# A change to a kernel

A Trainium2 kernel in raw Bass. Each change is traced through the code before it is run; then its result is given, and at the end why.

## The inputs

From the reference program:

~~~python
kernel_name = 'mk_gnn_ffn_d1_gnn_r32_b0f516'
~~~

The reference program's inputs, by name, type and shape:

~~~text
x: float32 [3125, 256]
src: int32 [53125]
dst: int32 [53125]
L0_gnn_Wq: float32 [256, 256]
L0_gnn_bq: float32 [256]
L0_gnn_Wk: float32 [256, 256]
L0_gnn_bk: float32 [256]
L0_gnn_Wv: float32 [256, 256]
L0_gnn_bv: float32 [256]
L0_gnn_Wskip: float32 [256, 256]
L0_gnn_bskip: float32 [256]
L0_gnn_ln1_g: float32 [256]
L0_gnn_ln1_b: float32 [256]
L0_gnn_W1: float32 [256, 1024]
L0_gnn_b1: float32 [1024]
L0_gnn_W2: float32 [1024, 256]
L0_gnn_b2: float32 [256]
L0_gnn_ln2_g: float32 [256]
L0_gnn_ln2_b: float32 [256]
L0_ffn_Wr: float32 [256, 8]
L0_ffn_br: float32 [8]
L0_ffn_W1: float32 [8, 256, 256]
L0_ffn_b1: float32 [8, 256]
L0_ffn_g1: float32 [8, 256]
L0_ffn_be1: float32 [8, 256]
L0_ffn_m1: float32 [8, 256]
L0_ffn_v1: float32 [8, 256]
L0_ffn_W2: float32 [8, 256, 256]
L0_ffn_b2: float32 [8, 256]
L0_ffn_g2: float32 [8, 256]
L0_ffn_be2: float32 [8, 256]
L0_ffn_m2: float32 [8, 256]
L0_ffn_v2: float32 [8, 256]
L0_ffn_Wo: float32 [8, 256, 256]
L0_ffn_bo: float32 [8, 256]
~~~

## The kernel

This version passes the check below. Parts that the changes do not touch are left out, as marked.

~~~python
from contextlib import ExitStack
import concourse.bass as bass
from concourse import mybir
F32 = mybir.dt.float32
BF16 = mybir.dt.bfloat16
F32R = mybir.dt.float32r
I32 = mybir.dt.int32
ALU = mybir.AluOpType
ACT = mybir.ActivationFunctionType
AX = mybir.AxisListType
P = 128
N, HID, E = 3125, 256, 53125
H, D = 4, 64
FF = 4 * HID
NB, BP = 25, 128
# ... lines 16 to 19 left out
LT = 2
# ... lines 21 to 24 left out
CP = 8
C = STEPS // CP
SG, SP_ = 2, STEPS // 2
W = LT * CP
CR = 4
RING = CR * CP
R = H * W
# ... lines 32 to 34 left out
NEG = -1.0e30
# ... lines 36 to 62 left out
SCALE = float(D) ** -0.5
def held(eng, turn):
    eng.sem_inc(turn, 1)
def project(nc, ctx, io, keep):
    c = ExitStack()
    with c:
        def sb(name, shape, dt=F32):
            return c.enter_context(nc.sbuf_tensor(name, shape, dt))
        def pb(name, shape):
            return c.enter_context(nc.psum_tensor(name, shape, F32))
        def sem(name):
            return ctx.enter_context(nc.semaphore(name))
# ... lines 75 to 94 left out
        before = sb("before", [TP, TG, NB])
# ... lines 96 to 122 left out
        s_st, s_mv, s_ve, s_rs = sem("s_st"), sem("s_mv"), sem("s_ve"), sem("s_rs")
# ... lines 124 to 129 left out
        ident, iotaF, iotaP, one = keep["ident"], keep["iotaF"], keep["iotaP"], keep["one"]
# ... lines 131 to 148 left out
        def _(sp):
# ... lines 150 to 166 left out
            with nc.allow_non_contiguous_dma(reason="one word per edge tile"):
# ... lines 168 to 181 left out
        def _(pool):
# ... lines 183 to 195 left out
            def roots(k):
                a, b = SGRP[k]
                pool.wait_ge(s_mv, b)
# ... lines 199 to 209 left out
            for g in range(SG):
                nc.gpsimd.indirect_dma_start(
                    out=grec[:, g, :], out_offset=None, in_=io["rec"],
                    in_offset=bass.IndirectOffsetOnAxis(ap=tidx[:, g:g + 1], axis=0)).then_inc(s_grec, 16)
# ... lines 214 to 221 left out
        def _(act):
# ... lines 223 to 226 left out
            def part(t):
                act.wait_ge(s_tr, t + 1)
                nc.scalar.activation(acc[:, t, 0:HID], psT[t % 2][:, 0:HID], ACT.Copy).then_inc(s_xt, 1)
            for t in range(NB):
# ... lines 231 to 240 left out
                if t == AT_PLACES:
                    act.wait_ge(s_tabpe, 3)
                    nc.scalar.activation(by_step(keep["srcI"][:, :]), as_made(psX[0], P), ACT.Copy).then_inc(s_srcI, 1)
                    nc.scalar.activation(by_step(keep["startN"][:, :]), as_made(psX[2], P), ACT.Copy)
                if AT_ENDS < t <= AT_ENDS + H:
# ... lines 246 to 249 left out
                    for l in range(LT):
                        nc.scalar.activation(keep["fwd"][:, :, h, 1 + l:W + 1:LT],
                                             psX[3][0:1, l * STEPS:(l + 1) * STEPS].rearrange("p (c j) -> p c j", c=C), ACT.Copy)
# ... lines 253 to 308 left out
        def _(dve):
            dve.wait_ge(s_iota, 2)
            nc.vector.tensor_copy(iotaP[:, :], iop[:, :]).then_inc(s_const, 1)
            nc.vector.tensor_copy(iotaF[:, :], iof[:, :]).then_inc(s_const, 1)
            nc.vector.memset(ones[:, :], 1.0).then_inc(s_const, 1)
            dve.wait_ge(s_const, 3)
            nc.vector.tensor_scalar(ident[:, :], iotaF[:, :], iotaP[:, 0:1], None, ALU.is_equal).then_inc(s_const, 1)
            def stats(t):
                nc.vector.bn_stats(st[:, t, :], xs[:, t, :]).then_inc(s_st, 1)
            def aggregate(t):
                dve.wait_ge(s_st, t + 1)
                nc.vector.bn_aggr(mv[:, t, :], st[:, t, :]).then_inc(s_mv, 1)
# ... lines 321 to 361 left out
                dve.wait_ge(s_const, 7)
                nc.vector.tensor_tensor(first[:, :], psX[0][0:NB, 0:1], iotaP[0:NB, :], ALU.add).then_inc(s_begun, 1)
                dve.wait_ge(s_begun, 1)
                nc.vector.tensor_scalar(begun[:, :], ioSf[:, :], first[:, 0:1], None, ALU.is_ge).then_inc(s_begun, 1)
            def tiles():
                dve.wait_ge(s_tabpe, 2)
                nc.vector.tensor_scalar(bs[:, :], psX[1][0:SP_, 0:SG], -1.0, None, ALU.add).then_inc(s_tile, 1)
                nc.vector.tensor_scalar(keep["brow"][:, :], psX[2][0:1, 0:STEPS], -1.0, None, ALU.add)
                dve.wait_ge(s_tile, 1)
                nc.vector.tensor_tensor(tidx[:, :], ioGf[:, :], bs[:, :], ALU.subtract).then_inc(s_tile, 1)
                nc.vector.tensor_scalar(bm[:, :], bs[:, :], -float(BP), None, ALU.mult).then_inc(s_tile, 1)
                nc.vector.memset(n0row[:, :], NEG)
                nc.vector.memset(one[:, :], 1.0)
            def query_rows():
                dve.wait_ge(s_wqs, 32)
                for k in range(KC):
                    a = HID + k * P
                    nc.vector.tensor_tensor(wqs[:, k, a:a + P], wqs[:, k, a:a + P], ident[:, :], ALU.add)
                dve.wait_ge(s_bqs, 64)
                nc.vector.tensor_copy(bqs[:, :], bqf[:, :]).then_inc(s_const, 1)
                nc.vector.tensor_copy(onesr[:, :], ones[:, 0:1].broadcast_to([P, P]))
                dve.wait_ge(s_const, 8)
                nc.vector.tensor_tensor(bqs[32:33, :], bqf[32:33, :], bqs[32:33, :], ALU.subtract)
            def relative():
                dve.wait_ge(s_grec, 16 * SG)
                dve.wait_ge(s_tile, 3)
                for g in range(SG):
                    nc.vector.tensor_scalar(drel[:, g, :], grec[:, g, TL:2 * TL], bm[:, g:g + 1], None, ALU.add).then_inc(s_rel, 1)
                for l in range(LT):
                    at = 2 * TL + l * P
                    nc.vector.tensor_reduce(mins[:, 0, l, :], grec[:, :, at:at + P], AX.X, ALU.min).then_inc(s_mins, 1)
                    nc.vector.tensor_reduce(mins[:, 1, l, :], grec[:, :, at + 1:at + P], AX.X, ALU.min).then_inc(s_mins, 1)
                    nc.vector.tensor_copy(mins[:, 2, l, :], grec[:, :, at]).then_inc(s_mins, 1)
                dve.wait_ge(s_rel, 2)
                nc.vector.tensor_copy(drelb[:, :, :], drel[:, :, :]).then_inc(s_rel, 1)
                nc.vector.memset(keep["fwd"][:, :, :, 0:1], NEG).then_inc(s_edge, 1)
                nc.vector.memset(keep["bwd"][:, :, :, 0:1], NEG).then_inc(s_edge, 1)
            def places():
                dve.wait_ge(s_tabpe, 3)
                nc.vector.tensor_copy(by_step(keep["dstR"][:, :]), as_made(psX[1], P)).then_inc(s_dstR, 1)
                nc.vector.tensor_scalar(by_step(v1[:, :]), as_made(psX[1], P), 0.0, NEG, ALU.is_lt, ALU.mult).then_inc(s_dstR, 1)
                nc.vector.tensor_scalar(by_step(v2[:, :]), as_made(psX[1], P), BP - 1.0, NEG, ALU.is_gt, ALU.mult).then_inc(s_dstR, 1)
            def ends():
                dve.wait_ge(s_tabpe, 4)
                dve.wait_ge(s_edge, 2)
                nc.vector.tensor_copy(by_step(n0row[:, 0:LT * STEPS]), as_made(psX[1], 1)).then_inc(s_edge, 1)
                nc.vector.tensor_copy(by_step(pbrow[:, :]), as_made(psX[0], 1)).then_inc(s_edge, 1)
                dve.wait_ge(s_dstR, 3)
                nc.vector.tensor_tensor(keep["valN"][:, :], v1[:, :], v2[:, :], ALU.add)
            nxt = n0row[:, 1:LT * STEPS + 1].rearrange("p (c w) -> p c w", w=W)
            pasts = pbrow[:, :].rearrange("p (c w) -> p c w", w=W)
            def backward(h):
                if h == 0:
                    dve.wait_ge(s_edge, 4)
                    nc.vector.tensor_copy(keep["nxt"][:, :, :], nxt)
                nc.vector.tensor_tensor(keep["bwd"][:, :, h, 1:W + 1], pasts[:, :, ::-1], nxt[:, :, ::-1], ALU.add)
            arrived(0)
            for t in range(4):
                stats(t)
            for t in range(4):
                aggregate(t)
            norm(0)
            norm(1)
            dve.wait_ge(s_bkv, 32)
            dve.wait_ge(s_pad, 2)
            for t in range(NB):
                early = [4, 5, 6, 7] if t == 0 else [t + 7] if t + 7 < NB else []
                if t + 2 < 4:
                    norm(t + 2)
                for n in early:
                    arrived(n)
                    stats(n)
                if 4 <= t + 2 < NB:
                    norm(t + 2)
                for n in early:
                    aggregate(n)
                rows(t)
                for p, work in ((AT_RECORDS, records), (AT_FIRSTS, firsts), (AT_INDEX, tiles), (9, query_rows), (AT_RELATIVE, relative),
                                (AT_PLACES, places), (AT_ENDS, ends)):
                    if t == p:
# ... lines 442 to 450 stand in the diff
    c = ExitStack()
    with c:
        def sb(name, shape, dt=F32):
            return c.enter_context(nc.sbuf_tensor(name, shape, dt))
        def pb(name, shape):
            return c.enter_context(nc.psum_tensor(name, shape, F32))
        def sem(name):
            return ctx.enter_context(nc.semaphore(name))
        ident, iotaF, iotaP, one = keep["ident"], keep["iotaF"], keep["iotaP"], keep["one"]
        q3, acc, brow = keep["q3"], keep["acc"], keep["brow"]
        wqs, bqs, onesr = keep["wqs"], keep["bqs"], keep["onesr"]
        s_kvo, s_drel = keep["s_kvo"], keep["s_drel"]
        dstR, valN = keep["dstR"], keep["valN"]
        ring = sb("ring", [P, W, CR + 1, HALFW])
        idx = sb("idx", [P, 2, W], I32)
        stc = sb("stc", [P, 2, H, W])
# ... lines 467 to 473 stand in the diff
        dif = sb("dif", [P, H, W])
        nrow = sb("nrow", [R, P])
        F1 = sb("F1", [R, P])
# ... lines 477 to 484 stand in the diff
        inh = sb("inh", [1, H, W])
        fd = sb("fd", [1, H])
        fm = sb("fm", [1, H])
        fx = sb("fx", [1, H])
        fac = sb("fac", [BP, H])
        qst = sb("qst", [BP, 2, 2 * HID])
        psQ = [pb(f"psQ{b}", [P, 512]) for b in range(NQ)]
        psA = [pb(f"psA{b}", [P, 512]) for b in range(NA)]
        psM = pb("psM", [P, 512])
        psR = pb("psR", [P, 512])
        tails = psR[0:1, 0:H * (W + 1)].rearrange("p (h w) -> p h w", h=H)
        heads = psR[0:1, 256:256 + H * (W + 1)].rearrange("p (h w) -> p h w", h=H)
        GM = 264
        s_set = sem("s_set")
        s_idx, s_stc = sem("s_idx"), sem("s_stc")
        s_kv = [sem(f"s_kv{k}") for k in range(CP)]
        s_bc = [sem(f"s_bc{b}") for b in range(2)]
        s_oht, s_noh = sem("s_oht"), sem("s_noh")
# ... lines 503 to 508 stand in the diff
        s_qres, s_zero = sem("s_qres"), sem("s_zero")
        s_reso = [sem(f"s_reso{b}") for b in range(2)]
        s_w1, s_row, s_hvd, s_res = sem("t_w1"), sem("t_row"), sem("t_hvd"), sem("t_res")
        keep.update(s_w1=s_w1, s_row=s_row, s_hvd=s_hvd, s_res=s_res)
        res_v = io["res"].rearrange("(t p) d -> p t d", p=BP)
        drel_row = io["drel"].rearrange("s l -> (s l)")
        block = c.enter_context(nc.Block())
        def walk(at):
            for place in range(STEPS + ADD_LAG):
                at(place // RING, place % RING, place < RING)
        def live(i, j, fresh, lag=0):
            return 0 <= RING * i + j - lag < STEPS
        def staged(i, j, fresh):
            return live(i, j - j % CP, fresh, CP)
        def onehot(b, k):
            if b < STEPS - NO:
                return oh[:, b % RING % NO, k, :]
            n = b - (STEPS - NO)
            return prod[:, n // 2, (n % 2) * LT * BP + k * BP:(n % 2) * LT * BP + (k + 1) * BP]
        def shared(i, j):
            return RING * i + j >= STEPS
        @block.sync
        def _(sp):
            def fetch(cc, par, fresh):
                if not fresh:
                    sp.wait_ge(s_qe, CP * (cc - 1))
                    sp.wait_ge(s_noh, cc - 1)
                sp.dma_start(ohT[par][:, :], drel_row[bass.ds(cc * (W * P), W * P)].partition_broadcast(BP)
                             ).then_inc(s_bc[par], 16)
            def store(t):
                sp.wait_ge(s_qres, t + 1)
                sp.dma_start(res_v[:, t, :], qst[:, t % 2, HID:2 * HID]).then_inc(s_reso[t % 2], 16)
            sp.wait_ge(s_drel, 16)
            fetch(0, 0, True)
            fetch(1, 1, True)
            for t in range(QEARLY + CP):
                store(t)
            fetch(2, 0, False)
            for t in range(QEARLY + CP, NB):
                store(t)
            fetch(3, 1, False)
            sp.wait_ge(s_qp, NB)
            for b in range(2):
                sp.wait_ge(s_reso[b], 16 * len(range(b, NB, 2)))
            sp.dma_start(wqs[:, :, :].rearrange("p k (t d) -> p (k t) d", d=HID)[:, 0:CH[0], :], res_v[:, 0:CH[0], :]).then_inc(s_res, 16)
            sp.dma_start(keep["gf"][:, :, :].rearrange("p (k q) n -> p k (q n)", k=KC),
                         io["L0_gnn_W1"].rearrange("(k p) n -> p k n", p=P)).then_inc(s_w1, 16)
            for n, a in (("g1b", "ln1_g"), ("be1", "ln1_b")):
                sp.dma_start(keep[n][:, :], io["L0_gnn_" + a].partition_broadcast(BP)).then_inc(s_row, 16)
            sp.dma_start(keep["b2f"][0:2, :], io["L0_gnn_b2"].partition_broadcast(2)).then_inc(s_row, 16)
            sp.dma_start(keep["b1r"][:, :], io["L0_gnn_b1"].rearrange("(c p) -> c p", p=P)).then_inc(s_row, 16)
            sp.dma_start(io["roots"].rearrange("l (q b) -> q l b", b=16), keep["vf"][:, :, :]).then_inc(s_hvd, 16)
            for cc in range(CR, C):
                fetch(cc, cc % 2, False)
            for b in range(2):
                sp.wait_ge(s_reso[b], 16 * len(range(b, NB, 2)))
        @block.gpsimd
        def _(pool):
            def at(i, j, fresh):
                if not live(i, j, fresh):
                    return
                step = RING * i + j
                cc, par = CR * i + j // CP, j // CP % 2
                if j % CP == 0:
                    pool.wait_ge(s_idx, cc + 1)
                if fresh and j == 0:
                    for b in range(KVB):
                        pool.wait_ge(s_kvo[b], 16 * len(range(b, NB, KVB)))
                if not (fresh and j < CP):
                    pool.wait_ge(s_prod, step - CP + 1)
                if not (fresh and j < RING - CP):
                    pool.wait_ge(s_agg, step - (RING - CP) + 1)
                for k in range(LT):
                    nc.gpsimd.indirect_dma_start(
                        out=ring[:, LT * (j % CP) + k, j // CP:j // CP + 2, :].rearrange("p t e -> p (t e)"),
                        out_offset=None, in_=io["kv"],
                        in_offset=bass.IndirectOffsetOnAxis(ap=idx[:, par, LT * (j % CP) + k:LT * (j % CP) + k + 1], axis=0)
                    ).then_inc(s_kv[j % CP], 16)
            walk(at)
            for b in range(LATE, STEPS):
                if b < STEPS - NO:
                    pool.wait_ge(s_agg, b - NO + 1)
                else:
                    pool.wait_ge(s_alpha, STEPS)
                for k in range(LT):
                    last = nc.gpsimd.tensor_scalar(onehot(b, k), iotaF[:, 0:BP], dstR[:, LT * b + k:LT * b + k + 1],
                                                   None, ALU.is_equal)
                last.then_inc(s_ohp, 1)
        @block.scalar
        def _(act):
            def project_out(t):
                act.wait_ge(s_qp, t + 1)
                if t >= 2:
                    act.wait_ge(s_qlo, t - 1)
                    act.wait_ge(s_reso[t % 2], 16 * (t // 2))
                nc.scalar.activation(qst[:, t % 2, :], psA[t % NA][:, :], ACT.Copy).then_inc(s_qres, 1)
                act.wait_ge(s_qres, t + 1)
                nc.scalar.activation(q3[:, 0, t, :], qst[:, t % 2, 0:HID], ACT.Copy).then_inc(s_qhi, 1)
                nc.scalar.activation(acc[:, t, 0:HID].rearrange("p (k n) -> p k n", k=KC),
                                     iotaF[:, :].unsqueeze(1).broadcast_to([P, KC, P]), ACT.Copy, scale=0.0).then_inc(s_zero, 1)
                act.wait_ge(s_qr1, t + 1)
                nc.scalar.activation(q3[:, 1, t, :], qst[:, t % 2, 0:HID], ACT.Copy).then_inc(s_qmid, 1)
            def places(cc, par, fresh):
                if not fresh:
                    act.wait_ge(s_kv[CP - 1], 16 * LT * (cc - 1))
                nc.scalar.activation(idx[:, par, :], keep["srcI"][:, bass.ds(W * cc, W)], ACT.Copy).then_inc(s_idx, 1)
            def starts(m, par):
                nc.scalar.activation(stc[:, par, :, :], keep["startN"][:, bass.ds(W * m, W)].unsqueeze(1).broadcast_to([P, H, W]),
                                     ACT.Copy).then_inc(s_stc, 1)
            places(0, 0, True)
            for t in range(QEARLY):
                project_out(t)
# ... lines 621 to 638 stand in the diff
                if live(i, j, fresh, PV_LAG):
                    sj = (j - PV_LAG) % RING
                    bc = CR * i + (j - PV_LAG) // CP
                    act.wait_ge(s_exp, bc + 1)
                    for k in range(LT if shared(i, j) is False else 1):
                        for h in range(H):
                            row = ring[:, LT * (sj % CP) + k, sj // CP, h * HW_:(h + 1) * HW_]
                            last = nc.scalar.activation(row[:, 0:D], row[:, 0:D], ACT.Copy, scale=row[:, D:HW_])
                    last.then_inc(s_pv, 1)
            walk(at)
        @block.tensor
        def _(pe):
            def expand(i, j, fresh):
                step, cc, par, jj = RING * i + j, CR * i + j // CP, j // CP % 2, j % CP
                if jj == 0:
                    pe.wait_ge(s_oht, cc + 1)
                if fresh and j < NB:
                    pe.wait_ge(s_qlo, j + 1)
                if not (fresh and j < NQ):
                    pe.wait_ge(s_prod, step - NQ + 1)
                blk = nc.tensor.value_load(brow[0:1, bass.ds(step, 1)], min_val=0, max_val=NB - 1)
                for k in range(LT):
                    w = LT * jj + k
                    for part in range(3):
                        last = nc.tensor.matmul(psQ[j % NQ][:, k * HID:(k + 1) * HID], ohT[par][:, w * P:(w + 1) * P],
                                                q3[:, part, bass.ds(blk, 1), :].rearrange("p a d -> p (a d)"),
                                                start=(part == 0), stop=(part == 2))
                last.then_inc(s_qe, 1)
            def rest(i, j, fresh):
                m = CR * i + j // CP - 1
                mpar = (j // CP - 1) % 2
                jj = j % CP if staged(i, j, fresh) else None
                if live(i, j, fresh, SUM_LAG):
                    b = RING * i + j - SUM_LAG
                    sj = (j - SUM_LAG) % RING
                    pe.wait_ge(s_pv, b + 1)
                    if b >= STEPS - PV_LAG:
                        pe.wait_ge(s_pvd, b - (STEPS - PV_LAG) + 1)
                    if b < LATE:
                        pe.wait_ge(s_oh, b + 1)
                    else:
                        pe.wait_ge(s_ohp, b - LATE + 1)
                    if fresh and j == SUM_LAG:
                        pe.wait_ge(s_qres, NB)
                    if not (fresh and j < SUM_LAG + NA):
                        pe.wait_ge(s_acc, b - NA + 1)
                    for k in range(LT):
                        last = nc.tensor.matmul(psA[sj % NA][0:BP, 0:HALFW], onehot(b, k),
                                                ring[:, LT * (sj % CP) + k, sj // CP, :], start=(k == 0), stop=(k == LT - 1))
                    last.then_inc(s_agg, 1)
                if jj == 0:
                    pe.wait_ge(s_mv, NV * m + V_ALPHA)
                    pe.wait_ge(s_stc, m + 1)
                    nc.tensor.transpose(psM[0:R, 0:P], alm[:, :, :].rearrange("p h w -> p (h w)"), ident[:, :])
                    nc.tensor.transpose(psM[0:R, P:2 * P], stc[:, mpar, :, :].rearrange("p h w -> p (h w)"),
# ... lines 694 to 702 stand in the diff
                    pe.wait_ge(s_mv, NV * m + V_B1)
                    nc.tensor.matmul(heads[:, :, 0:W], B1[:, 0:1], ident[0:R, 0:R], start=True, stop=True).then_inc(s_mp, 1)
                if jj == 4:
                    pe.wait_ge(s_mv, NV * m + V_FD)
                    nc.tensor.matmul(psR[0:R, 384:385], iv[:, :, :].rearrange("p h w -> p (h w)"), one[0:1, 0:1],
                                     start=True, stop=True).then_inc(s_mp, 1)
                if jj == 5:
                    pe.wait_ge(s_mv, NV * m + V_G)
                    nc.tensor.transpose(psM[:, GM:GM + R], Gm[:, :], ident[0:R, 0:R]).then_inc(s_mp, 1)
# ... lines 712 to 718 stand in the diff
                for k in range(KC):
                    nc.tensor.matmul(psA[t % NA][:, :], acc[:, t, k * P:(k + 1) * P], wqs[:, k, :], start=(k == 0), stop=False)
                nc.tensor.matmul(psA[t % NA][:, :], onesr[:, :], bqs[:, :], start=False, stop=True).then_inc(s_qp, 1)
            for t in range(QEARLY):
                project(t)
            def at(i, j, fresh):
                if live(i, j, fresh):
                    expand(i, j, fresh)
                if fresh and QEARLY + j < NB:
                    project(QEARLY + j)
                if j > 0:
                    rest(i, j - 1, fresh)
                elif not fresh:
                    rest(i - 1, RING - 1, False)
            walk(at)
        @block.vector
        def _(dve):
# ... lines 736 to 741 stand in the diff
                nc.vector.tensor_scalar(ohT[q % 2][:, :], ohT[q % 2][:, :], iotaP[0:BP, 0:1], None, ALU.is_equal).then_inc(s_oht, 1)
                dve.wait_ge(s_oht, cc + 1)
                nc.vector.tensor_scalar(noh[:, q:q + 1], ohT[q % 2][:, 0:1], -1.0, 1.0, ALU.mult, ALU.add).then_inc(s_noh, 1)
            def remainder(t):
                dve.wait_ge(s_qhi, t + 1)
                nc.vector.tensor_tensor(qst[:, t % 2, 0:HID], qst[:, t % 2, 0:HID], q3[:, 0, t, :], ALU.subtract).then_inc(s_qr1, 1)
            def lowest(t):
                dve.wait_ge(s_qmid, t + 1)
                nc.vector.tensor_tensor(q3[:, 2, t, :], qst[:, t % 2, 0:HID], q3[:, 1, t, :], ALU.subtract).then_inc(s_qlo, 1)
            remainder(0)
            remainder(1)
            lowest(0)
            build(0, 0, 0)
            for t in range(2, QEARLY):
                remainder(t)
                lowest(t - 1)
            def maximum(i, j, part):
                m = CR * i + j // CP - 1
                mpar = (j // CP - 1) % 2
                mv, mp = NV * m, NT * m
                at = (j % CP, part)
                def seen(n):
                    dve.wait_ge(s_mv, mv + n)
                if at == (0, 0):
                    dve.wait_ge(s_alpha, CP * m + CP)
                    nc.vector.tensor_tensor(alm[:, :, :], alpha[:, mpar, :, :],
                                            valN[:, bass.ds(W * m, W)].unsqueeze(1).broadcast_to([P, H, W]), ALU.add).then_inc(s_mv, 1)
                if at == (1, 0):
                    dve.wait_ge(s_mp, mp + T_IN)
                    dve.wait_ge(s_nrow, m + 1)
                    nc.vector.tensor_tensor_scan(out=F1[:, :], data0=nrow[:, 0:P], data1=psM[0:R, 0:P], initial=NEG,
                                                 op0=ALU.add, op1=ALU.max).then_inc(s_mv, 1)
                if at == (2, 1):
                    dve.wait_ge(s_mp, mp + T_TAIL)
                    nc.vector.tensor_tensor_scan(out=carry[:, :, :].rearrange("p h w -> p (h w)"),
# ... lines 777 to 791 stand in the diff
                    nc.vector.tensor_tensor_scan(out=B1[:, ::-1], data0=psM[0:R, P + 1:2 * P + 1][:, ::-1], data1=F2[:, ::-1], initial=NEG,
                                                 op0=ALU.add, op1=ALU.max).then_inc(s_mv, 1)
                if at == (4, 1):
                    dve.wait_ge(s_mp, mp + T_HEAD)
                    nc.vector.tensor_tensor_scan(out=back[:, :, :].rearrange("p h w -> p (h w)")[:, ::-1],
                                                 data0=keep["bwd"][:, bass.ds(m, 1), :, :].rearrange("p c h w -> p (c h w)"),
                                                 data1=heads.rearrange("p h w -> p (h w)")[:, ::-1],
                                                 initial=NEG, op0=ALU.add, op1=ALU.max).then_inc(s_mv, 1)
                if at == (4, 2):
                    seen(V_BACK)
# ... lines 802 to 819 stand in the diff
                                            ALU.subtract).then_inc(s_mv, 1)
                if at == (7, 0):
# ... lines 822 to 828 stand in the diff
                now = staged(i, j, fresh)
                if live(i, j, fresh, ADD_LAG):
                    b = step - ADD_LAG
                    blk = nc.vector.value_load(brow[0:1, bass.ds(b, 1)], min_val=0, max_val=NB - 1)
                if live(i, j, fresh):
                    dve.wait_ge(s_kv[jj], 16 * LT * (cc + 1))
                    dve.wait_ge(s_qe, step + 1)
                    if not (fresh and j < 2):
                        dve.wait_ge(s_alpha, step - 1)
                    nc.vector.tensor_tensor(prod[:, j % 2, :].rearrange("p (k d) -> p k d", k=LT),
                                            psQ[j % NQ][:, :].rearrange("p (k d) -> p k d", k=LT),
                                            ring[:, LT * jj:LT * jj + LT, q + 1, 0:HID], ALU.mult).then_inc(s_prod, 1)
                if now:
                    maximum(i, j, 0)
                if shared(i, j) and live(i, j, fresh, PV_LAG):
                    bp = step - PV_LAG
                    sp_ = (j - PV_LAG) % RING
                    dve.wait_ge(s_exp, bp // CP + 1)
                    row = ring[:, LT * (sp_ % CP) + 1, sp_ // CP, :].rearrange("p (h e) -> p h e", h=H)
                    nc.vector.tensor_tensor(row[:, :, 0:D], row[:, :, 0:D], row[:, :, D:HW_].broadcast_to([P, H, D]),
                                            ALU.mult).then_inc(s_pvd, 1)
                if live(i, j, fresh, SUM_LAG - 1) and not shared(i, j):
                    bo = step - SUM_LAG + 1
                    sj = (j - SUM_LAG + 1) % RING
                    if not (fresh and j < SUM_LAG - 1 + NO):
                        dve.wait_ge(s_agg, bo - NO + 1)
                    nc.vector.tensor_tensor(oh[:, sj % NO, :, :], iotaF[:, 0:BP].unsqueeze(1).broadcast_to([P, LT, BP]),
                                            dstR[:, bass.ds(LT * bo, LT)].unsqueeze(2).broadcast_to([P, LT, BP]),
                                            ALU.is_equal).then_inc(s_oh, 1)
                if now:
                    maximum(i, j, 1)
                if jj == 6 and live(i, j, fresh, -CP):
                    build(2 * i + (q + 1) // 2, cc + 1, (q + 1) % CR)
                if live(i, j, fresh, ADD_LAG):
                    sj = (j - ADD_LAG) % RING
                    dve.wait_ge(s_agg, b + 1)
                    if not (fresh and j < ADD_LAG + 1):
                        dve.wait_ge(s_acc, b)
                    if sj % CP == 0:
                        dve.wait_ge(s_resc, CR * i + (j - ADD_LAG) // CP + 1)
                    row = acc[:, bass.ds(blk, 1), :].rearrange("p a d -> p (a d)")
                    nc.vector.tensor_tensor(row, row, psA[sj % NA][0:BP, 0:HALFW], ALU.add).then_inc(s_acc, 1)
                if now:
                    maximum(i, j, 2)
                if live(i, j, fresh):
                    dve.wait_ge(s_prod, step + 1)
                    nc.vector.tensor_reduce(alpha[:, q % 2, :, LT * jj:LT * jj + LT].rearrange("p h w -> p w h"),
                                            prod[:, j % 2, :].rearrange("p (k h d) -> p k h d", k=LT, h=H), AX.X, ALU.add
                                            ).then_inc(s_alpha, 1)
                if fresh and QEARLY + j < NB:
                    remainder(QEARLY + j)
                if fresh and QEARLY + j <= NB:
                    lowest(QEARLY + j - 1)
                if (j - ADD_LAG + 1) % CP == 0 and live(i, j, fresh, ADD_LAG - 1):
                    br = step - ADD_LAG + 1
                    m = CR * i + (j - ADD_LAG + 1) // CP
                    blk = nc.vector.value_load(brow[0:1, bass.ds(br, 1)], min_val=0, max_val=NB - 1)
                    dve.wait_ge(s_mv, NV * m + V_FAC)
                    if fresh and j < ADD_LAG:
                        dve.wait_ge(s_zero, NB)
                    if not (fresh and j < ADD_LAG):
                        dve.wait_ge(s_acc, br)
                    row = acc[:, bass.ds(blk, 1), :].rearrange("p a (h e) -> p (a h) e", h=H)
                    nc.vector.tensor_tensor(row, row, fac[:, :].unsqueeze(2).broadcast_to([BP, H, HW_]), ALU.mult).then_inc(s_resc, 1)
            walk(at)
def tail(nc, ctx, io, keep):
    c = ExitStack()
    with c:
        def sb(name, shape, dt=F32):
            return c.enter_context(nc.sbuf_tensor(name, shape, dt))
        def pb(name, shape):
            return c.enter_context(nc.psum_tensor(name, shape, F32))
        def sem(name):
            return ctx.enter_context(nc.semaphore(name))
        ident, iotaF, iotaP, acc, scT = keep["ident"], keep["iotaF"], keep["iotaP"], keep["acc"], keep["scT"]
        xh = sb("xh", [P, KC, NPAD], F32R)
        xl = sb("xl", [P, KC, NPAD], F32R)
        wm = sb("wm", [P, 4, KC * FF], F32R)
        w1h, w1l = [wm[:, i, :].rearrange("p (k n) -> p k n", k=KC) for i in (0, 1)]
        w2h, w2l = [wm[:, i, :].rearrange("p (m n) -> p m n", m=FC) for i in (2, 3)]
# ... lines 909 to 962 left out
        s_mv = [sem(f"t_mv{k}") for k in range(3)]
# ... lines 964 to 985 left out
        for g in range(NC):
            T_USES += [("sc",)] if g == 1 else []
            T_USES += [("X", g - 2, 0), ("X", g - 2, 1), ("R", g - 2)] if g >= 2 else []
            T_USES += [("T", g + 1, 0), ("T", g + 1, 1)] if g + 1 < NC else []
        for g in (NC - 2, NC - 1):
            T_USES += [("X", g, 0), ("X", g, 1), ("R", g)]
# ... lines 992 to 1140 left out
        def _(act):
            def columns(kind, g, k):
# ... lines 1143 to 1146 left out
                nc.scalar.activation(tf[:, n % 2, 0:cols(g)], psT[:, 0:cols(g)], ACT.Copy)
                high = hTh[:, g % 2, k, 0:cols(g)] if kind == "T" else xh[:, k, tokens(g)]
                nc.scalar.activation(high, psT[:, 0:cols(g)], ACT.Copy).then_inc(s_th, 1)
            def plain(g):
# ... lines 1151 to 1153 left out
                for u in range(size(g)):
                    last = nc.scalar.activation(xn2[:, u, :], acc[:, first(g) + u, 0:HID], ACT.Identity, bias=nm[:, u:u + 1],
                                                scale=rs[:, 2, u:u + 1])
# ... lines 1157 to 1172 left out
            def hidden(layer, i):
                e, g = i // NC, i % NC
                for m in range(KC):
# ... lines 1176 to 1180 left out
                    bias, scale = scT[:, 2 * layer - 1, col:col + 1], scT[:, 2 * layer - 2, col:col + 1]
                    nc.scalar.activation(gf[:, n % 4, 0:cols(g)], ps, ACT.Relu, bias=bias, scale=scale).then_inc(s_ev, 1)
            def weight_high(e, l):
                n = 4 + 3 * e + l
                act.wait_ge(s_we[n % 4], 16 * (n // 4 + 1))
                nc.scalar.activation(half(e, l, 0), we[:, n % 4, :].rearrange("p (k n) -> p k n", k=KC), ACT.Copy).then_inc(s_wh, 1)
            def exponent(part, a, b):
                act.wait_ge(s_lg, LG_DONE[part])
                nc.scalar.activation(lg[:, a:b, :], lg[:, a:b, :], ACT.Exp).then_inc(s_ex, 1)
            def w1_high(q):
                nc.scalar.activation(w1h[:, q // 2, (q % 2) * CW:(q % 2 + 1) * CW], gf[:, q, :], ACT.Copy).then_inc(s_wh, 1)
# ... lines 1192 to 1196 left out
            for q in range(4):
                act.wait_ge(s_we[q], 16)
                nc.scalar.activation(w2h[:, 2 * q:2 * q + 2, :], we[:, q, :].rearrange("p (m n) -> p m n", m=2), ACT.Copy).then_inc(s_wh, 1)
# ... lines 1200 to 1233 left out
        def _(pe):
# ... lines 1235 to 1258 left out
            def router(g):
                bank_free(("R", g))
# ... lines 1261 to 1361 left out
            def keep_busy(n):
                for _ in range(n):
                    nc.tensor.matmul(psF[3][:, :].rearrange("p (a n) -> p a n", a=4), ident[:, :],
                                     iotaF[:, :].unsqueeze(1).broadcast_to([P, 4, P]), start=True, stop=True)
# ... lines 1366 to 1411 left out
        def _(dve):
# ... lines 1413 to 1416 left out
            def values(g):
# ... lines 1418 to 1435 left out
                last.then_inc(s_mv[0], 1)
                dve.wait_ge(s_mv[0], g + 1)
# ... lines 1438 to 1460 left out
            def second_stats(g):
# ... lines 1462 to 1469 left out
                last.then_inc(s_mv[1], 1)
                dve.wait_ge(s_mv[1], g + 1)
# ... lines 1472 to 1480 left out
            def second_norm(g):
# ... lines 1482 to 1496 left out
                last.then_inc(s_mv[2], 1)
                dve.wait_ge(s_mv[2], g + 1)
# ... lines 1499 to 1506 left out
            def logits(g):
                n = size(g)
                got = psT[:, 0:2 * NE * n].rearrange("p (u e) -> p u e", u=n)
                dve.wait_ge(s_pt, t_at["R", g] + 1)
# ... lines 1511 to 1514 left out
            def softmax_in(part, a, b):
                g = (NC - 3, NC - 1)[part]
                dve.wait_ge(s_pd, td_at["R", g] + 1)
# ... lines 1518 to 1587 left out
            nc.vector.tensor_scalar(ones2[:, :], iotaF[:, :], 0.0, 1.0, ALU.mult, ALU.add)
# ... lines 1589 to 1660 left out
def build(nc, io):
# ... lines 1662 to 1667 left out
    with ExitStack() as ctx:
        keep = {}
        def sb(stack, name, shape, dt=F32):
            keep[name] = stack.enter_context(nc.sbuf_tensor("k_" + name, shape, dt))
        sb(ctx, "ident", [P, P])
        sb(ctx, "iotaF", [P, P])
        sb(ctx, "iotaP", [P, 1])
        sb(ctx, "one", [1, 1])
# ... lines 1676 to 1684 left out
        with ExitStack() as summed:
            sb(summed, "acc", [BP, NB, HALFW])
            with ExitStack() as graph:
# ... lines 1688 to 1693 left out
                for n in ("dstR", "startN", "valN"):
                    sb(graph, n, [P, LT * STEPS])
                for n in ("fwd", "bwd"):
                    sb(graph, n, [1, C, H, W + 1], BF16)
                sb(graph, "nxt", [1, C, W], BF16)
# ... lines 1699 to 1719 left out
~~~

## The check

Each version is built for the chip and then run in the instruction-level simulator with its race detector on. The run must end, and the outputs must be finite and agree with the reference within bounds. A version can fail by a data race, a semaphore race, a deadlock, NaN or inf, wrong values, a read of memory that it has not written, or a refusal by the build. The simulator fills memory that was never written with NaN and refuses most reads of bytes that still belong to an earlier tile.

## Change 1, to the kernel above

~~~diff
--- before.py
+++ after.py
@@ -442,9 +442,8 @@
                         work()
                 if AT_ENDS < t <= AT_ENDS + H:
                     backward(t - AT_ENDS - 1)
-(V_ALPHA, V_F1, V_CARRY, V_INH, V_CIN, V_F2, V_B1, V_BACK, V_IV, V_FD, V_FMIN, V_OH0, V_NEXT, V_BIN, V_G,
- V_DIFF, V_FAC) = range(1, 18)
-NV = 17
+(V_ALPHA, V_F1, V_CARRY, V_F2, V_B1, V_BACK, V_IV, V_FD, V_G, V_DIFF, V_FAC) = range(1, 12)
+NV = 11
 (T_IN, T_TAIL, T_CARRY, T_HEAD, T_IV, T_OUT, T_FAC) = range(1, 8)
 NT = 7
 def attend(nc, ctx, io, keep):
@@ -467,7 +466,7 @@
         ohT = [sb(f"ohT{b}", [BP, W * P], BF16) for b in range(2)]
         noh = sb("noh", [BP, CR])
         oh = sb("oh", [P, NO, LT, BP])
-        oh0 = sb("oh0", [1, BP])
+        orow = sb("orow", [1, BP])
         prod = sb("prod", [P, 2, LT * HID])
         alpha = sb("alpha", [P, 2, H, W])
         alm = sb("alm", [P, H, W])
@@ -477,8 +476,6 @@
         F2 = sb("F2", [R, P])
         B1 = sb("B1", [R, P])
         Gm = sb("Gm", [R, P])
-        cin = sb("cin", [R, 1])
-        bin_ = sb("bin_", [R, 1])
         carry = sb("carry", [1, H, W + 1])
         back = sb("back", [1, H, W + 1])
         iv = sb("iv", [1, H, W])
@@ -503,6 +500,7 @@
         s_qe, s_prod, s_alpha = sem("s_qe"), sem("s_prod"), sem("s_alpha")
         s_mv, s_mp = sem("s_maxv"), sem("s_maxp")
         s_nrow, s_exp, s_fx, s_resc = sem("s_nrow"), sem("s_exp"), sem("s_fx"), sem("s_rescaled")
+        s_drop, s_inh = sem("s_drop"), sem("s_inh")
         s_pvd = sem("s_pv_dve")
         s_pv, s_oh, s_ohp, s_agg, s_acc = sem("s_pv"), sem("s_oh"), sem("s_oh_pool"), sem("s_agg"), sem("s_acc")
         s_qp, s_qhi, s_qr1, s_qmid, s_qlo = sem("s_qp"), sem("s_qhi"), sem("s_qr1"), sem("s_qmid"), sem("s_qlo")
@@ -621,18 +619,23 @@
             def at(i, j, fresh):
                 if j % CP == 1 and live(i, j - 1, fresh, -CP):
                     places(CR * i + j // CP + 1, (j // CP + 1) % 2, fresh and j < CP)
+                m = CR * i + j // CP - 1
+                jj = j % CP
+                if staged(i, j, fresh) and jj == 3:
+                    act.wait_ge(s_mv, NV * m + V_CARRY)
+                    nc.scalar.activation(inh[:, :, :], carry[:, :, 0:W], ACT.Copy).then_inc(s_inh, 1)
                 if fresh and QEARLY + j < NB:
                     project_out(QEARLY + j)
-                m = CR * i + j // CP - 1
-                jj = j % CP
                 if staged(i, j, fresh):
                     if jj == 0:
                         starts(m, (j // CP - 1) % 2)
                         act.wait_ge(s_mp, NT * m + T_IN)
                         nc.scalar.activation(nrow[:, 0:P], psM[0:R, P:2 * P], ACT.Copy).then_inc(s_nrow, 1)
                     if jj == 6:
-                        act.wait_ge(s_mv, NV * m + V_FMIN)
-                        nc.scalar.activation(fx[:, :], fm[:, :], ACT.Exp, scale=SCALE).then_inc(s_fx, 1)
+                        act.wait_ge(s_mv, NV * m + V_FD)
+                        nc.scalar.activation(fm[:, :], fd[:, :], ACT.Relu, scale=-1.0).then_inc(s_drop, 1)
+                        act.wait_ge(s_drop, m + 1)
+                        nc.scalar.activation(fx[:, :], fm[:, :], ACT.Exp, scale=-SCALE).then_inc(s_fx, 1)
                         act.wait_ge(s_mv, NV * m + V_DIFF)
                         out = ring[:, :, (j // CP - 1) % CR, :].rearrange("p w (h e) -> p h w e", h=H)[:, :, :, D]
                         nc.scalar.activation(out, dif[:, :, :], ACT.Exp, scale=SCALE).then_inc(s_exp, 1)
@@ -694,9 +697,11 @@
                                         ident[:, :]).then_inc(s_mp, 1)
                 if jj == 1:
                     pe.wait_ge(s_mv, NV * m + V_F1)
+                    if m:
+                        nc.tensor.matmul(tails[:, :, 0], one[0:1, 0:1], carry[:, :, W], start=True, stop=True)
                     nc.tensor.matmul(tails[:, :, 1:W + 1], F1[:, P - 1:P], ident[0:R, 0:R], start=True, stop=True).then_inc(s_mp, 1)
                 if jj == 2:
-                    pe.wait_ge(s_mv, NV * m + V_INH)
+                    pe.wait_ge(s_inh, m + 1)
                     nc.tensor.matmul(psR[0:R, 128:129], inh[:, :, :].rearrange("p h w -> p (h w)"), one[0:1, 0:1],
                                      start=True, stop=True).then_inc(s_mp, 1)
                 if jj == 3:
@@ -712,7 +717,7 @@
                 if jj == 6:
                     pe.wait_ge(s_fx, m + 1)
                     pe.wait_ge(s_mv, NV * m + V_DIFF)
-                    nc.tensor.matmul(psM[0:BP, 400:400 + H], oh0[:, :], fx[:, :], start=True, stop=True).then_inc(s_mp, 1)
+                    nc.tensor.matmul(psM[0:BP, 400:400 + H], orow[:, :], fx[:, :], start=True, stop=True).then_inc(s_mp, 1)
             def project(t):
                 if t >= NA:
                     pe.wait_ge(s_qres, t - NA + 1)
@@ -736,6 +741,7 @@
             nc.vector.memset(psM[0:R, 2 * P:2 * P + 1], 0.0).then_inc(s_set, 1)
             nc.vector.memset(tails, NEG).then_inc(s_set, 1)
             nc.vector.memset(heads, NEG).then_inc(s_set, 1)
+            nc.vector.memset(orow[:, :], 1.0)
             dve.wait_ge(s_set, 3)
             def build(turn, cc, q):
                 dve.wait_ge(s_bc[q % 2], 16 * turn + 16)
@@ -777,15 +783,9 @@
                                                  data0=keep["fwd"][:, bass.ds(m, 1), :, :].rearrange("p c h w -> p (c h w)"),
                                                  data1=tails.rearrange("p h w -> p (h w)"),
                                                  initial=NEG, op0=ALU.add, op1=ALU.max).then_inc(s_mv, 1)
-                if at == (2, 2):
-                    seen(V_CARRY)
-                    nc.vector.tensor_copy(inh[:, :, :], carry[:, :, 0:W]).then_inc(s_mv, 1)
-                if at == (3, 0):
+                if at == (3, 1):
                     dve.wait_ge(s_mp, mp + T_CARRY)
-                    nc.vector.tensor_copy(cin[:, :], psR[0:R, 128:129]).then_inc(s_mv, 1)
-                if at == (3, 1):
-                    seen(V_CIN)
-                    nc.vector.tensor_tensor_scan(out=F2[:, :], data0=nrow[:, 0:P], data1=psM[0:R, 0:P], initial=cin[:, 0:1],
+                    nc.vector.tensor_tensor_scan(out=F2[:, :], data0=nrow[:, 0:P], data1=psM[0:R, 0:P], initial=psR[0:R, 128:129],
                                                  op0=ALU.add, op1=ALU.max).then_inc(s_mv, 1)
                 if at == (3, 2):
                     seen(V_F2)
@@ -802,18 +802,10 @@
                     nc.vector.tensor_tensor(iv[:, :, :], back[:, :, 1:W + 1],
                                             keep["nxt"][:, bass.ds(m, 1), :].broadcast_to([1, H, W]), ALU.add).then_inc(s_mv, 1)
                     nc.vector.tensor_tensor(fd[:, :], tails[:, :, 0], back[:, :, 0], ALU.subtract).then_inc(s_mv, 1)
-                if at == (5, 0):
-                    seen(V_FD)
-                    nc.vector.tensor_scalar(fm[:, :], fd[:, :], 0.0, None, ALU.min).then_inc(s_mv, 1)
-                    nc.vector.tensor_scalar(oh0[:, :], iotaF[0:1, 0:BP], dstR[0:1, bass.ds(W * m, 1)], None,
-                                            ALU.is_equal).then_inc(s_mv, 1)
+                if at == (5, 1):
                     dve.wait_ge(s_mp, mp + T_IV)
-                    nc.vector.tensor_copy(tails[:, :, 0], carry[:, :, W]).then_inc(s_mv, 1)
-                    nc.vector.tensor_copy(bin_[:, :], psR[0:R, 384:385]).then_inc(s_mv, 1)
-                if at == (5, 1):
-                    seen(V_BIN)
                     nc.vector.tensor_tensor_scan(out=Gm[:, ::-1], data0=psM[0:R, P + 1:2 * P + 1][:, ::-1], data1=F2[:, ::-1],
-                                                 initial=bin_[:, 0:1], op0=ALU.add, op1=ALU.max).then_inc(s_mv, 1)
+                                                 initial=psR[0:R, 384:385], op0=ALU.add, op1=ALU.max).then_inc(s_mv, 1)
                 if at == (6, 0):
                     dve.wait_ge(s_mp, mp + T_OUT)
                     nc.vector.tensor_tensor(dif[:, :, :], alm[:, :, :], psM[:, GM:GM + R].rearrange("p (h w) -> p h w", h=H),
@@ -822,7 +814,7 @@
                     dve.wait_ge(s_mp, mp + T_FAC)
                     at_noh = (j // CP - 1) % CR
                     nc.vector.tensor_scalar(fac[:, :], psM[0:BP, 400:400 + H], noh[:, at_noh:at_noh + 1], None,
-                                            ALU.add).then_inc(s_mv, 1)
+                                            ALU.max).then_inc(s_mv, 1)
             def at(i, j, fresh):
                 step = RING * i + j
                 cc, q, jj = CR * i + j // CP, j // CP, j % CP
~~~

### Trace

1. The hunks in order.
   - Constants: the V_ list shrinks from 17 names to 11, and NV becomes 11.
   - Buffers: `oh0` becomes `orow`, both [1, BP]; `cin` and `bin_` go.
   - Semaphores: `s_drop` and `s_inh` are added.
   - ACT: it copies `carry` to `inh` at jj 3. At jj 6 it forms `fm` by Relu and `fx` by Exp with `scale=-SCALE`.
   - PE: jj 1 gains a matmul from `carry[:, :, W]` into `tails[:, :, 0]` (bank psR); jj 2 waits on `s_inh`; jj 6 uses `orow`.
   - DVE: one memset of `orow` is added. The `inh`, `cin`, `fm`, `oh0`, `tails` and `bin_` instructions go. Two scans take `initial` from psR columns 128 and 384, and `fac` uses max.

2. Does the count of `s_mv` still match the names? The increments per block m are:
   - (0,0) alm 1, (1,0) F1 2, (2,1) carry 3, (3,1) F2 4, (3,2) B1 5.
   - (4,1) back 6, (4,2) iv 7 and fd 8, (5,1) Gm 9, (6,0) dif 10, (7,0) fac 11.
   - The order is that of `(V_ALPHA, V_F1, V_CARRY, V_F2, V_B1, V_BACK, V_IV, V_FD, V_G, V_DIFF, V_FAC)`.

   The first wait for block 1 is 11 + 1, and block 0 ends at 11. No remaining line names V_INH, V_CIN, V_FMIN, V_OH0, V_NEXT or V_BIN. `s_mp` still gets 7 per block, because the new matmul at jj 1 carries no increment.

3. The matmul into `tails[:, :, 0]`: does it give what the old copy gave? The old copy ran at (5,0) of block m-1, after fd had read column 0, and left carry's last column for block m. The new one runs at jj 1 of block m under `if m:`. `walk` is a Python range, so m is an ordinary integer.
   - At m = 0 column 0 keeps NEG from `nc.vector.memset(tails, NEG)`, which `dve.wait_ge(s_set, 3)` covers.
   - At m = 1 PE waits for s_mv >= 13, and V_CARRY of block 0 was 3, so carry is complete.
   - Shapes: stationary [1,1] and moving [1,4] give [1,4] with a step of 17 words. K = 1, the factor is `one` = 1.0, and all are F32. Values near -1e30 stay finite.

4. Does `start=True` on both matmuls damage data? The Trainium skill's PSUM page says that the flag clears written bits over the bank and quadrants and leaves the data. Neither matmul accumulates; each overwrites its own columns. The second leaves column 0 alone, so the pair is sound.

5. Overwrite hazards of that matmul.
   - Column 0 was last read by fd of m-1 (V_FD), long before V_F1 of m.
   - carry is rewritten at (2,1) only after `dve.wait_ge(s_mp, mp + T_TAIL)`. That increment sits on the second matmul, and the TensorE page says that matmuls start and complete in program order, so the first has finished.
   - No DVE read of psR is open: the last of block m-1 is the Gm scan (V_G), which is below the awaited V_F1 of m.

6. The `inh` copy on ACT. The write waits for `NV * m + V_CARRY`; PE reads after `pe.wait_ge(s_inh, m + 1)`; DVE reads psR column 128 after T_CARRY.
   - Can ACT overwrite `inh` of m while PE reads it? V_CARRY of m+1 follows DVE's T_CARRY wait in m, so no.
   - Can DVE overwrite carry under ACT's read? T_CARRY of m follows s_inh, and DVE waited for it at (3,1), so no.

7. Is there a cycle through the new wait? Take place 11 (jj 3, m 0).
   - ACT's copy now stands before `project_out(QEARLY + 11)`. It needs DVE's carry of place 10, part 1, which needs PE `rest` of jj 1, called at place 10.
   - That `rest` needs V_F1 from place 9 and, in later places, s_pv of a step 1 + SUM_LAG places back. Those come from earlier ACT places; the lag values are left out, but place 10 of ACT is already behind it.
   - DVE at place 11 part 1 waits for T_CARRY. PE reaches it after `expand` and `project(QEARLY + 11)`, which wait on earlier `s_qres` and `s_qlo`. ACT has issued `inh` before its own wait for `s_qr1`, which DVE gives only at the end of place 11.

   Had the copy stood after `project_out`, that would have closed a loop; the moved position avoids it. In the last block, at places STEPS + 3 and following, no projection remains, and the same chain runs without it.

8. Scans with `initial=psR[0:R, 128:129]` and `psR[0:R, 384:385]`: are they legal? The PSUM page limits VectorE to one PSUM tensor input and says that pointer scalars do not count. F2 has psM as data1 and nrow from SBUF; Gm has psM as data0 and F2 from SBUF. Each has one PSUM tensor. The scalar is [64,1] F32, and everything starts at partition 0.

9. Can PE write psR or psM under those scans?
   - During F2, PE's next write to psR is heads, behind V_B1, after V_F2.
   - During Gm, PE's next write to psM is behind V_G, and its next to psR behind V_F1 of m+1.
   - Does ACT read psM then? Its one read, into `nrow`, is covered by `s_nrow`, which DVE awaits before F1.

   The aggregation matmuls go to psA and the expansion to psQ. No bank is shared.

10. fm and fx. Before: exp(SCALE * min(fd, 0)). Now fm = relu(-fd) = -min(fd, 0), and the exponent takes -SCALE, so the value is the same. At m = 0 with fd near -1e30, fm is 1e30 and Exp gives 0, as before. The read of fm after its write is guarded by `act.wait_ge(s_drop, m + 1)`. fd is rewritten only in block m+1, after DVE's T_FAC wait, which follows s_fx and so the Relu. fm and fx are rewritten after V_FD of m+1, behind that same wait.

11. fac. psM[0:128, 400:404] now holds fx on every row. noh is 0 on the row of the block's first edge and 1 elsewhere. Max gives max(fx, 0) = fx where noh is 0, and max(fx, 1) = 1 elsewhere, since fx does not exceed exp(0). The old sum gave fx + 0 and 0 + 1. Does noh mark the same edge as the old `oh0`? noh takes `ohT[q % 2][:, 0:1]`, the first word of chunk cc; `oh0` took `dstR[0:1, W*m]`, the same edge. The old sum already needed that complement.

12. `orow`: written under that name by `nc.vector.memset(orow[:, :], 1.0)`, with no increment. PE reads it first after V_DIFF of block 0, an increment of a much later DVE instruction; the PSUM page calls the VectorE queue strict FIFO, and many DVE instructions and waits stand between. It is not rewritten.

13. Removed waits: `seen(V_FD)`, `seen(V_CIN)` and `seen(V_BIN)` guarded only removed operands. T_CARRY and T_IV remain in front of the scans. F2 was seen at (3,2) before Gm reads it. Memory does not grow. Two semaphores are added; the total is not formed in the printed lines.

14. Weighing: no step leaves a fault open. The riskiest new access is the PE write of `tails[:, :, 0]` from `carry`, closed by the V_F1 wait before it and the T_TAIL wait after it. Next is the ACT `inh` copy, closed by its place before `project_out`. The forecast is a pass; what remains is the builder's handling of a PSUM `initial` and the unseen semaphore total.

Verdict before the run: it passes the check (chance of passing: 88 in 100).

### Result

The version passed the check. It also gave the right result on a Trainium2 chip.

## Why change 1 passed

A near version deadlocked:

~~~text
DeadlockException: Deadlock detected!
simulate(): machine quiescent with 16 timeline(s) still parked — deadlock:
  Core 0: ACT waits for DVE, DVE waits for PE, PE waits for ACT.
  Core 0: ACT is stuck at I-3053 (Activation, kernel.py:608): s_qr1 (Sem176) is 20 and must be >= 21. DVE I-15397 (TensorTensor, kernel.py:753) would add 1, but comes 3 instructions after I-15391, where DVE is stuck; 4 more instructions would add to it.
  Core 0: DVE is stuck at I-15391 (TensorScalarPtr, kernel.py:788): s_maxp (Sem161) is 2 and must be >= 3. PE I-5999 (Matmult, kernel.py:705) woul
~~~

From that version to this one:

~~~diff
--- before.py
+++ after.py
@@ -620,8 +620,11 @@
                 if j % CP == 1 and live(i, j - 1, fresh, -CP):
                     places(CR * i + j // CP + 1, (j // CP + 1) % 2, fresh and j < CP)
+                m = CR * i + j // CP - 1
+                jj = j % CP
+                if staged(i, j, fresh) and jj == 3:
+                    act.wait_ge(s_mv, NV * m + V_CARRY)
+                    nc.scalar.activation(inh[:, :, :], carry[:, :, 0:W], ACT.Copy).then_inc(s_inh, 1)
                 if fresh and QEARLY + j < NB:
                     project_out(QEARLY + j)
-                m = CR * i + j // CP - 1
-                jj = j % CP
                 if staged(i, j, fresh):
                     if jj == 0:
@@ -629,7 +632,4 @@
                         act.wait_ge(s_mp, NT * m + T_IN)
                         nc.scalar.activation(nrow[:, 0:P], psM[0:R, P:2 * P], ACT.Copy).then_inc(s_nrow, 1)
-                    if jj == 3:
-                        act.wait_ge(s_mv, NV * m + V_CARRY)
-                        nc.scalar.activation(inh[:, :, :], carry[:, :, 0:W], ACT.Copy).then_inc(s_inh, 1)
                     if jj == 6:
                         act.wait_ge(s_mv, NV * m + V_FD)
~~~

The riskiest place is where ACT hands `inh` to PE. In this version the wait on `V_CARRY` and the copy stand before `project_out(QEARLY + j)`.

The near version put them after it. Its message gives `s_maxp` at 2 with 3 needed, which is `T_CARRY` of block 0, so DVE stands at jj 3, place 11. ACT waits for `s_qr1` to reach 21, the wait `act.wait_ge(s_qr1, t + 1)` with t = 20. That fits `QEARLY` = 9, inferred because its definition is left out.

DVE raises `s_qr1` in `remainder(QEARLY + j)`, later in the same place than its `T_CARRY` wait. PE gives `T_CARRY` only after `pe.wait_ge(s_inh, m + 1)`, and ACT's `inh` copy was still behind `project_out`. The message is cut off at PE, but it says that PE waits for ACT, and by the hunk's line numbers its kernel.py:705 is the matmul right after `pe.wait_ge(s_inh, m + 1)`. The two versions differ only in the place of the copy that raises `s_inh`.

With the copy moved up, ACT needs only `V_CARRY`, which DVE gives at place 10, so the loop opens. The deciding rule comes from the code: each engine's waits run in program order, and a handoff needed for another engine's progress must precede any wait on that engine whose increment comes later there than its wait for the handoff's consumer. The message shows the cycle.

The trace in hindsight. Step 7 decided it: it named the loop that a copy after `project_out` would close, and the near run hit that loop.

Step 13 is false in its list: "Removed waits: `seen(V_FD)`, `seen(V_CIN)` and `seen(V_BIN)`". The diff removes four DVE `seen` waits; the fourth is `seen(V_CARRY)` before the old `inh` copy. `act.wait_ge(s_mv, NV * m + V_CARRY)` takes its place, as step 6 quotes.

The other numbers recount: 11 `s_mv` increments per block, 13 for `V_F1` of block 1, a step of 17 words.

Step 7's lags and step 13's semaphore total rested on left-out lines. The pass settles the semaphore total and the build's acceptance of a PSUM `initial`; the chip run gave the right result too.

To carry over. When a copy moves to an engine that also runs another chain of handoffs, check that it stands before any wait whose increment comes later, on the other engine, than that engine's wait for the copy's consumer.
